# A change to a kernel

A Trainium2 kernel in raw Bass. Each change is traced through the code before it is run; then its result is given, and at the end why.

## The inputs

The reference program's inputs, by name, type and shape:

~~~text
L0_attn_x: float32 [16, 256, 128]
L0_attn_Wq: float32 [128, 128]
L0_attn_Wk: float32 [128, 128]
L0_attn_Wv: float32 [128, 128]
L0_attn_Wbeta: float32 [128, 4]
L0_attn_Wo: float32 [128, 128]
L0_attn_g_norm: float32 [32]
L0_ffn_W_r: float32 [128, 128]
L0_ffn_W_k: float32 [128, 128]
L0_ffn_W_v: float32 [128, 128]
L0_ffn_mu_r: float32 [128]
L0_ffn_mu_k: float32 [128]
L1_attn_Wq: float32 [8, 16, 128, 64]
L1_attn_bq: float32 [8, 16, 64]
L1_attn_Wk: float32 [8, 16, 128, 64]
L1_attn_bk: float32 [8, 16, 64]
L1_attn_Wv: float32 [8, 16, 128, 64]
L1_attn_bv: float32 [8, 16, 64]
L1_attn_Wo: float32 [8, 1024, 128]
L1_attn_bo: float32 [8, 128]
L1_attn_ln1_s: float32 [8, 128]
L1_attn_ln1_b: float32 [8, 128]
L1_attn_W1: float32 [8, 128, 512]
L1_attn_b1: float32 [8, 512]
L1_attn_W2: float32 [8, 512, 128]
L1_attn_b2: float32 [8, 128]
L1_attn_ln2_s: float32 [8, 128]
L1_attn_ln2_b: float32 [8, 128]
L1_ffn_weight: float32 [128, 128]
L1_ffn_ln_gamma: float32 [128]
L1_ffn_ln_beta: float32 [128]
L2_attn_Wq: float32 [128, 128]
L2_attn_bq: float32 [128]
L2_attn_Wk: float32 [128, 128]
L2_attn_bk: float32 [128]
L2_attn_Wv: float32 [128, 128]
L2_attn_bv: float32 [128]
L2_ffn_wi_w: float32 [512, 128]
L2_ffn_wo_w: float32 [128, 512]
L2_ffn_lora_As: float32 [8, 16, 128]
L2_ffn_lora_Bs: float32 [8, 512, 16]
L2_ffn_top_k_indices: int32 [2]
L2_ffn_top_k_values: float32 [2]
L3_attn_Wq: float32 [128, 128]
L3_attn_bq: float32 [128]
L3_attn_Wk: float32 [128, 128]
L3_attn_bk: float32 [128]
L3_attn_Wv: float32 [128, 128]
L3_attn_bv: float32 [128]
L3_attn_Wpos: float32 [128, 128]
L3_attn_Wout: float32 [128, 128]
L3_attn_bout: float32 [128]
L3_attn_u_bias: float32 [16, 8]
L3_attn_v_bias: float32 [16, 8]
L3_attn_ln_gamma: float32 [128]
L3_attn_ln_beta: float32 [128]
L3_ffn_w_gate: float32 [352, 128]
L3_ffn_w_up: float32 [352, 128]
L3_ffn_w_down: float32 [128, 352]
~~~

## The kernel

This version passes the check below. Parts that the changes do not touch are left out, as marked.

~~~python
import math
from contextlib import ExitStack
import concourse.bass as bass
import numpy as np
from concourse import mybir
F32 = mybir.dt.float32
I32 = mybir.dt.int32
BF16 = mybir.dt.bfloat16
ALU = mybir.AluOpType
ACT = mybir.ActivationFunctionType
AX = mybir.AxisListType
P = 128
B, T, D = 16, 256, 128
QT = 4
GT = QT * P
G = B * T // GT
NQ = GT // T
TQ = T // P
# ... lines 19 to 60 left out
class Ev:
    def __init__(self, sem, per=1, credit=0, base=0):
        self.sem, self.per, self.credit, self.base = sem, per, credit, base
    def wait(self, eng, t, k=None):
        eng.wait_ge(self.sem, t * self.per + ((self.per if k is None else k) + self.credit + self.base))
    def wait_free(self, eng, t, k=None):
        eng.wait_ge(self.sem, t * self.per + ((self.per if k is None else k) + self.base))
    def ended(self, groups):
        return self.base + self.credit + groups * self.per
    def grant(self, eng):
        eng.sem_inc(self.sem, self.credit)
class Step:
    def __init__(self, ev, at):
# ... lines 74 to 89 stand in the diff
            if low <= s - lag < high:
                fn(s - lag, (s - lag) % 2)
    opening()
    for layer in range(layers):
        parts = parts_of(layer)
        for s in range(G):
            if s < len(hooks):
                hooks[s](layer)
            slot(parts, s, -G if layer else 0, G)
    for s in range(G, G + 3):
        slot(parts, s, 0, G)
STAGES = ("ffn0", "attn0", "ffn0", "ffn1", "attn1", "ffn1", "ffn2", "attn2", "ffn2", "ffn3", "attn3", "ffn3")
def macaron(nc, A, out, stages=STAGES):
    ctx = ExitStack()
    with ctx:
# ... lines 105 to 109 left out
        evs, after_stage = {}, {"a0": "attn0", "f2": "ffn2"}
        def ev(name, per=1, credit=0, by=None, after=None):
            old = evs.get(after)
            if old:
                e = Ev(old.sem, per, credit, old.ended(G * stages.count(after_stage[after[:2]])) - credit)
# ... lines 115 to 121 left out
        taken = {}
        def stage_memory(stage):
# ... lines 124 to 140 left out
        stats = sb("stats", [P, 2, QT, 6])
# ... lines 142 to 163 left out
        x_written = ev("x_written", credit=2, by="vector")
        ln_stats = ev("ln_stats", per=2)
        ln_rstd = ev("ln_rstd", per=2)
        ln_applied = ev("ln_applied")
        xt_psum = ev("xt_psum", credit=2, by="tensor")
# ... lines 169 to 174 stand in the diff
                return g + n * G
            def stats_dve(g, u):
                if n:
                    x_written.wait(nc.vector, t(g) - G)
                elif isinstance(g, int) and g == 1:
                    nc.vector.wait_ge(loaded, 16)
                for q in range(QT):
                    last = nc.vector.bn_stats(stats[:, u, q, :], tile(g, q))
# ... lines 183 to 185 left out
                for q in range(QT):
                    last = nc.vector.bn_aggr(meanvar[:, u, q, :], stats[:, u, q, :])
                last.then_inc(ln_stats.sem, 1)
            def rstd_pool(g, u):
                ln_stats.wait(nc.gpsimd, t(g))
                apart(nc.gpsimd)
                nc.gpsimd.tensor_scalar(rstd[:, u, :], meanvar[:, u, :, 1], slope, offset, ALU.mult, ALU.add)\
# ... lines 193 to 196 left out
            def apply_dve(g, u):
# ... lines 198 to 209 left out
            def copy_act(g, u):
                xt_psum.wait(nc.scalar, t(g))
# ... lines 212 to 218 stand in the diff
        pos_dram = nc.dram_tensor("pos_dram", (2, 3, P, D), BF16, kind="Internal").ap()
        def gate(eng, n):
            if n:
                return lambda: x_written.wait(eng, n * G - 1)
            return None
# ... lines 224 to 231 left out
        used = set(stages)
        if "ffn0" in used:
            scratch = stage_memory("ffn0")
# ... lines 235 to 255 left out
        def ffn0(n, rep):
            stats_dve, rstd_pool, apply_dve, transpose_pe, copy_act = ln_steps(n, 1e-5)
            def rk_pe(g, u):
# ... lines 259 to 280 left out
            def v_pe(g, u):
# ... lines 282 to 287 left out
            def add_dve(g, u):
# ... lines 289 to 293 left out
                                        ALU.mult).then_inc(f0_mul.sem, 1)
# ... lines 295 to 303 stand in the diff
            w1 = load("w1", [P, P], A["L1_ffn_weight"])
# ... lines 305 to 324 left out
            def ffn1_weights_dve(dve):
                dve.wait_ge(f1_wall, 1)
                steps = [
                    lambda: nc.vector.tensor_scalar(w1s[:, 1:2], bank[:, 5, 2:3], 1.0 / (P * P), None, ALU.mult),
                    lambda: nc.vector.tensor_scalar(w1s[:, 2:3], w1s[:, 1:2], 1e-5, None, ALU.add),
                    lambda: nc.vector.reciprocal(w1s[:, 3:4], w1s[:, 2:3]),
                    lambda: nc.vector.tensor_scalar(w1q[:], w1[:], w1s[:, 3:4], MAGIC, ALU.mult, ALU.add),
# ... lines 332 to 334 left out
                for i, step in enumerate(steps):
                    step().then_inc(f1_wq, 1)
# ... lines 337 to 347 left out
        def ffn1(n, rep):
            stats_dve, rstd_pool, apply_dve, transpose_pe, _ = ln_steps(n, 1e-5, 1e-3)
# ... lines 350 to 376 left out
            def quant_dve(g, u):
# ... lines 378 to 384 left out
            def product_pe(g, u):
                s = g + rep * G
                f1_quant.wait(nc.tensor, s)
                x_written.wait_free(nc.tensor, g + n * G)
# ... lines 389 to 392 left out
            def add_dve(g, u):
                f1_psum.wait(nc.vector, g + rep * G)
                nc.vector.scalar_tensor_tensor(tiles(g), bank[:, 2 + u, :].rearrange("p (q d) -> p q d", q=QT),
                                               f1_s[:, 4:5], tiles(g), ALU.mult, ALU.add)\
                    .then_inc(x_written.sem, 1)
# ... lines 398 to 404 stand in the diff
            programs["scalar"].append(lambda e: over_groups(e, [(0, affine_act)], gate(e, n)))
        FF2, FB2, EXPERTS, RANK = 512, 4, 8, 16
        if "ffn2" in used:
            scratch = stage_memory("ffn2")
# ... lines 409 to 435 left out
            f2_relu0 = ev("f2_relu0", per=FB2)
# ... lines 437 to 462 left out
        def ffn2(n, rep):
            stats_dve, rstd_pool, apply_dve, transpose_pe, copy_act = ln_steps(n, 1e-5)
# ... lines 465 to 474 left out
            def relu_act(g, u):
                s = g + rep * G
                for f in range(FB2):
                    f2_up.wait(nc.scalar, s, f + 1)
                    nc.scalar.activation(f2_a[:, f % 2, :], bank[:, 2 + 2 * (f % 2), :], ACT.Relu)\
                        .then_inc(f2_relu0.sem, 1)
            def relu_dve(g, u):
                s = g + rep * G
                f2_psum.wait_free(nc.vector, s)
                for f in range(FB2):
# ... lines 485 to 488 left out
                    f2_relu0.wait(nc.vector, s, f + 1)
                    nc.vector.scalar_tensor_tensor(f2_h[:, u, f, :], f2_a[:, f % 2, :], topv[:, 0:1],
                                                   f2_b[:, f % 2, :], ALU.mult, ALU.add).then_inc(f2_sum.sem, 1)
            def down_pe(g, u):
                s = g + rep * G
                f2_sum.wait(nc.tensor, s)
                x_written.wait_free(nc.tensor, g + n * G)
# ... lines 496 to 501 left out
            def add_dve(g, u):
# ... lines 503 to 510 stand in the diff
            programs["scalar"].append(lambda e: over_groups(e, [(0, copy_act), (1, relu_act)], gate(e, n)))
# ... lines 512 to 514 left out
        def fp4_steps(src, dst, scale, inv, v, m, nb):
            blocks = lambda a: a.rearrange("p (n k) -> p n k", k=BLOCK)
            spread = lambda a: a.unsqueeze(2).to_broadcast([a.shape[0], nb, BLOCK])
            return [
# ... lines 519 to 525 left out
                lambda: nc.vector.tensor_tensor(v, v, m, ALU.add),
# ... lines 527 to 530 left out
        if "ffn3" in used:
            scratch = stage_memory("ffn3")
# ... lines 533 to 546 left out
            f3_nb = sb("f3_nb", [P, 2, QT])
# ... lines 548 to 557 left out
            f3_upc = scratch("f3_upc", [P, 2, QT, FF3])
            f3_xq = scratch("f3_xq", [P, 2, QT, D])
            f3_hq = scratch("f3_hq", [P, 2, QT, FF3])
            f3_hT = scratch("f3_hT", [P, 2, len(F3B), GT])
            f3_wstep = sem("f3_wstep")
            f3_bias = ev("f3_bias", per=2, after="f2_relu0")
            FP4_MADE = 8
            f3_xstep = ev("f3_xstep", per=FP4_MADE)
            f3_hstep = ev("f3_hstep", per=FP4_MADE)
            f3_xabs = ev("f3_xabs", after="f2_relu1")
            f3_habs = ev("f3_habs", after="f2_up")
# ... lines 569 to 577 left out
            def ffn3_weights_dve(dve, first, many):
                for j, (w, rows, cols) in list(enumerate(W_JOBS))[first:first + many]:
# ... lines 580 to 583 left out
                    for k, step in enumerate(steps):
                        step().then_inc(f3_wstep, 1)
                        dve.wait_ge(f3_wstep, j * FP4_STEPS + k + 1)
        def ffn3(n, rep):
            stats_dve, rstd_pool, _, _, copy_act = ln_steps(n, 1e-5)
            by_block = lambda a: a.rearrange("p (n k) -> p n k", k=BLOCK)
            spread = lambda a, nb: a.unsqueeze(2).to_broadcast([P, nb, BLOCK])
            def bias_pool(g, u):
                s = g + rep * G
                ln_rstd.wait(nc.gpsimd, g + n * G)
                nc.gpsimd.tensor_tensor(f3_nb[:, u, :], meanvar[:, u, :, 0], rstd[:, u, :], ALU.mult)\
                    .then_inc(f3_bias.sem, 1)
                f3_bias.wait(nc.gpsimd, s, 1)
                apart(nc.gpsimd)
                nc.gpsimd.tensor_scalar(f3_nb[:, u, :], f3_nb[:, u, :], -1.0, None, ALU.mult).then_inc(f3_bias.sem, 1)
            def apply_act(g, u):
                f3_bias.wait(nc.scalar, g + rep * G)
# ... lines 601 to 625 left out
            def x_round_dve(g, u):
# ... lines 627 to 643 left out
            def up_pe(qs):
                def fn(g, u):
                    s = g + rep * G
                    xt_ready.wait(nc.tensor, g + n * G)
                    if n and isinstance(g, int) and g == 0:
                        x_written.wait(nc.tensor, n * G - 1)
# ... lines 650 to 655 left out
            def silu_act(qs):
                def fn(g, u):
                    s = g + rep * G
                    if qs[0] == 0:
                        if n and isinstance(g, int) and g == 0:
                            x_written.wait(nc.scalar, n * G - 1)
# ... lines 662 to 701 left out
            def h_scale_dve(g, u):
# ... lines 703 to 708 left out
            def turn_pe(i):
                r0, rows = F3B[i]
                def fn(g, u):
# ... lines 712 to 714 left out
                    if i == 0:
                        x_written.wait(nc.tensor, g + n * G - 1)
# ... lines 717 to 723 left out
                def fn(g, u):
                    s = g + rep * G
                    if i == 0:
                        f3_psum.wait_free(nc.scalar, s)
                    f3_turned.wait(nc.scalar, s, i + 1)
                    nc.scalar.activation(f3_hT[0:rows, u, i, :], bank[0:rows, 6 + i % 2, :], ACT.Copy)\
                        .then_inc(f3_copied.sem, 1)
# ... lines 731 to 740 left out
            def add_dve(g, u):
# ... lines 742 to 750 stand in the diff
                    (2, turn_pe(2)), (2, down_pe)], gate(e, n)))
            programs["scalar"].append(lambda e: over_groups(
                e, [(2, copy_act), (2, silu_act((0, 1))), (4, copy_h_act(0)), (4, copy_h_act(1)),
                    (2, silu_act((2, 3))), (3, h_abs_act), (4, copy_h_act(2)), (1, x_abs_act), (0, apply_act)]))
        if "attn2" in used:
            scratch = stage_memory("attn2")
# ... lines 757 to 768 left out
            a2_rowr = sb("a2_rowr", [1, 2, P])
# ... lines 770 to 776 stand in the diff
            a2_sum = scratch("a2_sum", [P, 2, QT])
# ... lines 778 to 793 left out
            def rotated(dst, src):
# ... lines 795 to 797 left out
                nc.vector.tensor_tensor(b[:, :, :, 1], a[:, :, :, 1], a[:, :, :, 0], ALU.add).then_inc(a2_wstep, 1)
# ... lines 799 to 814 left out
        def attn2(n, rep):
            stats_dve, rstd_pool, _, _, _ = ln_steps(n, 1e-5)
# ... lines 817 to 820 left out
            def bias_pool(g):
# ... lines 822 to 830 left out
                nc.gpsimd.tensor_scalar(a2_nb[:, u, :], a2_nb[:, u, :], -1.0, None, ALU.mult).then_inc(a2_bias.sem, 1)
# ... lines 832 to 849 left out
            def proj_pe(g):
                u = g % 2
                xt_ready.wait(nc.tensor, g + n * G)
                if g == 0:
                    x_written.wait(nc.tensor, n * G - 1)
# ... lines 855 to 865 left out
            def rope_dve(g):
# ... lines 867 to 869 left out
                for i in range(2):
                    a2_proj.wait(nc.vector, g, i + 1)
                    nc.vector.scalar_tensor_tensor(
# ... lines 873 to 875 left out
                        ALU.add, ALU.mult).then_inc(a2_qkr.sem, 1)
            def values_dve(g):
# ... lines 878 to 880 left out
                nc.vector.tensor_tensor(a2_v[:, g % 3, :, :], bank[:, 4, :].rearrange("p (q d) -> p q d", q=QT),
                                        bv2[:].unsqueeze(1).to_broadcast([P, QT, D]), ALU.add).then_inc(a2_vr.sem, 1)
# ... lines 883 to 895 left out
                def fn(g):
                    a2_s.wait(nc.vector, g, b + 1)
                    if g >= 1:
                        a2_pr.wait(nc.vector, g - 1, b + 1)
                    nc.vector.tensor_reduce(a2_neg[:, b * TQ:(b + 1) * TQ],
                                            bank[:, 5 + b, :].rearrange("p (i t) -> p i t", i=TQ), AX.X, ALU.max,
                                            negate=True).then_inc(a2_negd.sem, 1)
# ... lines 903 to 927 left out
                def fn(g):
                    a2_t.wait(nc.scalar, g, b + 1)
                    if g >= 1:
                        a2_o.wait(nc.scalar, g - 1, b + 1)
                    nc.scalar.activation(a2_pT[:, b, :, :].rearrange("p j t -> p (j t)"), bank[:, 7, :], ACT.Copy)\
                        .then_inc(a2_tc.sem, 1)
                return fn
            def pv_pe(b):
                def fn(g):
                    a2_tc.wait(nc.tensor, g, b + 1)
                    a2_vr.wait(nc.tensor, g)
                    if b == 0:
                        x_written.wait(nc.tensor, g + n * G - 1)
# ... lines 941 to 947 left out
            def inverse_dve(g):
                a2_pr.wait(nc.vector, g)
                if g >= 2:
                    x_written.wait(nc.vector, g + n * G - 2)
                nc.vector.reciprocal(a2_inv[:, g % 2, :], a2_sum[:, g % 2, :]).then_inc(a2_invd.sem, 1)
            def add_dve(g):
                a2_o.wait(nc.vector, g)
                a2_invd.wait(nc.vector, g)
                for q in range(QT):
# ... lines 957 to 970 stand in the diff
                 (1, transpose_pe), (4, pv_pe(1))]))
# ... lines 972 to 975 left out
        if "attn0" in used:
            scratch = stage_memory("attn0")
# ... lines 978 to 1059 left out
        def attn0(n, rep):
            stats_dve, rstd_pool, apply_dve, transpose_pe, copy_act = ln_steps(n, 1e-5)
# ... lines 1062 to 1065 left out
            HEAD_ROWS = range(DK0 - 2, DK0 - 5, -1)
# ... lines 1067 to 1097 left out
            def squares_dve(g):
                a0_kept.wait(nc.vector, g)
                nc.vector.tensor_reduce(a0_rn[:], a0_sq.rearrange("p q (h k) -> p (q h) k", k=DK0),
                                        AX.X, ALU.add).then_inc(a0_ss.sem, 1)
# ... lines 1102 to 1289 left out
                def fn(g):
                    a0_p["x5"].wait(nc.scalar, g, b + 1)
                    src = first_bank(b).rearrange("p (s c) -> p s c", c=64)
                    for j in range(2):
                        last = nc.scalar.activation(a0_X5[blk(2 * j + 1), of_seq(b), blk(j)],
                                                    src[blk(2 * j), :, blk(j)], ACT.Copy)
                    last.then_inc(a0_c["x5"].sem, 1)
# ... lines 1297 to 1309 left out
                def fn(g):
                    a0_p["i21"].wait(nc.scalar, g, b + 1)
                    src = second_bank(b)[:, 0:TQ * H0 * DK0].rearrange("p (s c) -> p s c", c=DK0)
                    nc.scalar.activation(a0_I64[blk(1), of_seq(b), blk(0)], src[0:DK0, :, :], ACT.Copy, scale=-1.0)\
                        .then_inc(a0_c["i21"].sem, 1)
# ... lines 1315 to 1326 left out
                def fn(g):
                    a0_p["it5"].wait(nc.scalar, g, b + 1)
                    src = first_bank(b).rearrange("p (s c) -> p s c", c=64)
                    for j in range(2):
                        last = nc.scalar.activation(a0_It[blk(2 * j), of_seq(b), blk(2 * j + 1)],
                                                    src[blk(j), :, blk(j)], ACT.Copy, scale=-1.0)
                    last.then_inc(a0_c["it5"].sem, 1)
# ... lines 1334 to 1345 left out
                def fn(g):
                    a0_p["x6"].wait(nc.scalar, g, b + 1)
                    src = second_bank(b).rearrange("p (s c) -> p s c", c=64)
                    nc.scalar.activation(a0_X6[64:P, of_seq(b), :], src[0:64, :, :], ACT.Copy)\
                        .then_inc(a0_c["x6"].sem, 1)
                return fn
            def it6_pe(b):
                def fn(g):
                    a0_c["it5"].wait(nc.tensor, g, b + 1)
                    a0_c["x6"].wait(nc.tensor, g, b + 1)
                    for m, i in enumerate(each(b)):
                        last = nc.tensor.matmul(first_bank(b)[0:64, m * 64:(m + 1) * 64], a0_X6[:, i, :],
                                                a0_It[:, i, 64:P], start=True, stop=True)
                    last.then_inc(a0_p["it6"].sem, 1)
                return fn
            def it6_act(b):
                def fn(g):
                    a0_p["it6"].wait(nc.scalar, g, b + 1)
                    src = first_bank(b).rearrange("p (s c) -> p s c", c=64)
                    nc.scalar.activation(a0_It[0:64, of_seq(b), 64:P], src[0:64, :, :], ACT.Copy, scale=-1.0)\
                        .then_inc(a0_c["it6"].sem, 1)
# ... lines 1367 to 1382 left out
                def fn(g):
                    a0_p["e1" if c else "err"].wait(nc.scalar, g, b + 1)
                    if g >= 1 and not c:
                        a0_out.wait(nc.scalar, g - 1)
                    src = first_bank(b) if c else second_bank(b)
                    nc.scalar.activation(a0_err[:, b, c, :], src[:, 0:D], ACT.Copy)\
                        .then_inc(a0_c["e1" if c else "err"].sem, 1)
                return fn
            def state_pe(b):
                def fn(g):
                    a0_c["err"].wait(nc.tensor, g, b + 1)
                    nc.tensor.matmul(first_bank(b)[:, 0:D], a0_k[:, g % 2, b, :], a0_err[:, b, 0, :],
                                     start=True, stop=True).then_inc(a0_p["S"].sem, 1)
                return fn
            def state_act(b):
                def fn(g):
                    a0_p["S"].wait(nc.scalar, g, b + 1)
                    for h in range(H0):
                        last = nc.scalar.activation(a0_S[blk(h), b, blk(h)], first_bank(b)[blk(h), blk(h)], ACT.Copy)
                    last.then_inc(a0_c["S"].sem, 1)
                return fn
            def rest_pe(b):
                def fn(g):
                    q1 = b * TQ + 1
                    a0_c["S"].wait(nc.tensor, g, b + 1)
                    nc.tensor.matmul(second_bank(b)[:, 0:D], a0_T[:, g % 3, 2, q1 * P:(q1 + 1) * P], a0_S[:, b, :],
                                     start=True, stop=False)
                    nc.tensor.matmul(second_bank(b)[:, 0:D], NEG_IDENT, a0_vb[:, g % 2, q1, :],
                                     start=False, stop=True).then_inc(a0_p["r"].sem, 1)
                return fn
            def rest_act(b):
                def fn(g):
                    a0_p["r"].wait(nc.scalar, g, b + 1)
                    nc.scalar.activation(a0_r[:, b, :], second_bank(b)[:, 0:D], ACT.Copy, scale=-1.0)\
                        .then_inc(a0_c["r"].sem, 1)
# ... lines 1418 to 1446 left out
            def square_out_dve(g):
                a0_c["o"].wait(nc.vector, g)
                if g + 2 < G:
                    a0_sub.wait(nc.vector, g + 2, 2 * (DK0 - 2 - HEAD_ROWS[-1]) + 4)
                nc.vector.tensor_tensor(a0_os[:], a0_o[:], a0_o[:], ALU.mult).then_inc(a0_osq.sem, 1)
                a0_osq.wait(nc.vector, g, 1)
                nc.vector.tensor_reduce(a0_orn[:], by_head(a0_os[:]), AX.X, ALU.add).then_inc(a0_osq.sem, 1)
# ... lines 1454 to 1461 left out
            def norm_out_dve(g):
# ... lines 1463 to 1466 left out
            def out_turn_pe(g):
                a0_onorm.wait(nc.tensor, g)
                if g >= 1:
                    x_written.wait(nc.tensor, g - 1 + n * G)
# ... lines 1471 to 1484 left out
            def add_dve(g):
                a0_out.wait(nc.vector, g)
                nc.vector.tensor_tensor(tiles(g), bank[:, 1 - g % 2, :].rearrange("p (q d) -> p q d", q=QT), tiles(g),
                                        ALU.add).then_inc(x_written.sem, 1)
            with_parity = lambda fn: lambda g: fn(g, g % 2)
            def over_slots(parts):
                for s in range(G + 4):
                    for lag, fn in parts:
                        if 0 <= s - lag < G:
                            fn(s - lag)
            def both(step):
# ... lines 1496 to 1501 stand in the diff
                    if i >= 4:
# ... lines 1503 to 1527 left out
            def program_pe(e):
                if n:
                    x_written.wait(e, n * G - 1)
# ... lines 1531 to 1540 left out
            def program_act(e):
                over_slots(
# ... lines 1543 to 1546 left out
                    + [(0, with_parity(copy_act))] + both(lambda b: err_act(b, 1))
                    + [(2, heads_act(0, a0_zq))] + both(o_act))
            def program_dve(e):
                e.wait_ge(consts_loaded, 16 * (len(loads) - FIRST_LOADS))
                attn0_weights_dve(e)
                quantise = lambda first, many: (1, at_first(lambda: ffn3_weights_dve(e, first, many)))
# ... lines 1553 to 1559 stand in the diff
                for a in (a0_Z, a0_It, a0_I02, a0_I64, a0_X5, a0_X6, a0_S):
                    last = nc.gpsimd.memset(a[:], 0.0)
                last.then_inc(a0_zeroed, 1)
            def program_pool(e):
                over_slots([(0, with_parity(rstd_pool)), (0, at_first(clear_pool)), (4, out_pool), (1, unit_pool), (1, values_pool),
# ... lines 1565 to 1573 left out
        if "attn1" in used:
            scratch = stage_memory("attn1")
# ... lines 1576 to 1650 left out
        def attn1(n, rep):
            stats_dve, rstd_pool, apply_dve, transpose_pe, _ = ln_steps(n, 1e-5)
# ... lines 1653 to 1661 left out
            def weights_sync(sp):
# ... lines 1663 to 1683 left out
                if n:
                    x_written.wait(sp, n * G - 1)
# ... lines 1686 to 1696 left out
            def steps(layer):
# ... lines 1698 to 1780 left out
                    def fn(g, u):
                        lns[i]["applied"].wait(nc.tensor, turn(g))
                        for q in range(QT):
                            last = nc.tensor.transpose(bank[:, 0, q * P:(q + 1) * P], a1_xn[:, i, q, :], ident)
                        last.then_inc(lns[i]["back"].sem, 1)
# ... lines 1786 to 1876 left out
                    def fn(g, u):
                        t = turn(g)
                        a1_read["v"].wait(nc.gpsimd, t, i + 1)
                        nc.gpsimd.tensor_tensor(a1_kv[:, i % 4, :], a1_kv[:, i % 4, :], a1_kr[:, i % 4, :],
                                                ALU.mult)\
                            .then_inc(a1_ratio.sem, 1)
# ... lines 1883 to 1895 left out
                def norm_stats_dve(i):
                    def fn(g, u):
# ... lines 1898 to 1901 left out
                        last.then_inc(e["stats"].sem, 1)
                        e["stats"].wait(nc.vector, t, 1)
# ... lines 1904 to 1906 left out
                        last.then_inc(e["stats"].sem, 1)
                    return fn
                def norm_act(i):
                    def fn(g, u):
                        t, e = turn(g), lns[i]
                        e["rstd"].wait(nc.scalar, t)
                        for q in range(QT):
                            last = nc.scalar.activation(a1_xn[:, i, q, :], bank[:, 0, q * P:(q + 1) * P], ACT.Identity,
                                                        scale=a1_rs[:, i, q:q + 1], bias=a1_nm[:, i, q:q + 1])
                        last.then_inc(e["applied"].sem, 1)
# ... lines 1917 to 1938 left out
                def norm_rstd_pool(i):
                    def fn(g, u):
                        t, e = turn(g), lns[i]
                        e["stats"].wait(nc.gpsimd, t)
# ... lines 1943 to 1956 left out
                for w in range(NB1):
# ... lines 1958 to 2002 left out
                    if w == 2 and first_layer:
                        dve.append((-2, stats_dve))
                    if w == 3 and first_layer:
                        dve.append((-2, apply_dve))
# ... lines 2007 to 2012 left out
                    if w == 2 and first_layer:
                        pool.append((-2, rstd_pool))
# ... lines 2015 to 2021 left out
            def fin_pe(g, u):
                a1_f_copied.wait(nc.tensor, g)
                x_written.wait_free(nc.tensor, g + n * G)
                for q in range(QT):
# ... lines 2026 to 2031 stand in the diff
                                        ALU.add).then_inc(x_written.sem, 1)
            def program_pe(e):
                first_turn_pe(0, 0)
                if n:
                    x_written.wait(e, n * G - 1)
                over_layers(e, NL1, lambda layer: steps(layer)[0], NO_HOOKS)
                over_groups(e, [(0, fin_pe)])
            def program_act(e):
                if n:
                    x_written.wait(e, n * G - 1)
# ... lines 2042 to 2081 left out
            def program_dve(e):
                for step in (stats_dve, apply_dve):
                    for g in range(2):
                        step(g, g)
                def bias_qv(layer):
                    if layer:
                        a1_read["q"].wait(e, layer * G - 1)
                        a1_read["v"].wait(e, layer * G - 1)
                    nc.vector.tensor_copy(bq1[:], cols_qk[:, bass.ds((NL1 + layer) * NB1, NB1)])
# ... lines 2091 to 2097 stand in the diff
                over_layers(e, NL1, lambda layer: steps(layer)[3], NO_HOOKS)
                a1_zt.wait(e, NL1 * G - 1)
                over_groups(e, [(0, fin_pool)])
# ... lines 2101 to 2105 left out
        H3, DH3, ST, NS3 = 16, 8, 32, 4
# ... lines 2107 to 2109 left out
        if "attn3" in used:
            scratch = stage_memory("attn3")
            def half_scratch(name, shape):
                return scratch(name, shape[:-1] + [shape[-1] // 2]).bitcast(BF16)
# ... lines 2114 to 2130 left out
            a3_shift = sb("a3_shift", [P, H3])
            shift_row = sb("shift_row", [H3, D])
            shift_rest = sb("shift_rest", [H3, D])
            shift_split = sb("shift_split", [H3, 2, SPLITS, D], BF16)
            wqT3, wkT3, wvT3, woT3 = (sb(f"w3{k}T", [P, P]) for k in ("q", "k", "v", "out"))
            turns += [(w3["q"][:], [(wqT3[:], None)]), (w3["k"][:], [(wkT3[:], SC3)]),
                      (w3["v"][:], [(wvT3[:], None)]), (w3["out"][:], [(woT3[:], None)])]
# ... lines 2138 to 2145 stand in the diff
            a3_pT = scratch("a3_pT", [P, 8, TQ, T])
            a3_ng = scratch("a3_ng", [P, 4, TQ])
            a3_cT = scratch("a3_cT", [P, NQ, NS3, T])
            a3_inv = scratch("a3_inv", [P, TQ, H3])
            a3_cn = scratch("a3_cn", [P, TQ, D])
            a3_cnT = scratch("a3_cnT", [P, T])
            a3_split = half_scratch("a3_split", [P, 2, SPLITS, T])
            a3_rest = scratch("a3_rest", [P, 2, T])
            U3 = H3 * NQ
# ... lines 2155 to 2163 left out
            a3_qk_psum = ev("a3_qk_psum", per=NQ, after="a0_ss")
            a3_v_psum = ev("a3_v_psum", per=NQ, after="a0_rnd")
            a3_x1 = ev("a3_x1", per=2 * NQ, after="a0_proj")
            a3_r1 = ev("a3_r1", per=2 * NQ, after="a0_kept")
            a3_x2 = ev("a3_x2", per=2 * NQ, after="a0_turned")
            a3_x3 = ev("a3_x3", per=2 * NQ, credit=2, by="gpsimd", after="a0_act_step")
            a3_vc = ev("a3_vc", per=NQ, after="a0_unit")
# ... lines 2171 to 2248 left out
        def attn3(n, rep):
            stats_dve, rstd_pool, apply_dve, transpose_pe, _ = ln_steps(n, 1e-5, 1e-5)
# ... lines 2251 to 2257 left out
            def proj_pe(b):
                def fn(g, u):
                    s = g + rep * G
                    xt_ready.wait(nc.tensor, g + n * G)
# ... lines 2262 to 2268 stand in the diff
                        .then_inc(a3_qk_psum.sem, 1)
                    for j in range(TQ):
# ... lines 2271 to 2277 left out
                def fn(g, u):
                    s = g + rep * G
                    a3_qk_psum.wait(nc.scalar, s, b + 1)
                    for k in ks:
                        a3_kept[k].wait_free(nc.scalar, s, 16 * (b + 1))
                        nc.scalar.activation(a3_split[:, k, 0, :], cols(k), ACT.Identity, bias=b3[:, k:k + 1])\
                            .then_inc(a3_x1.sem, 1)
                return fn
            def rest_dve(b, ks):
                def fn(g, u):
                    s = g + rep * G
                    a3_x1.wait(nc.vector, s, 2 * (b + 1))
                    for k in ks:
                        a3_x3.wait_free(nc.vector, s, 2 * b + k + 1)
                        nc.vector.scalar_tensor_tensor(a3_rest[:, k, :], cols(k), b3[:, k:k + 1], a3_split[:, k, 0, :],
                                                       ALU.add, ALU.subtract).then_inc(a3_r1.sem, 1)
# ... lines 2294 to 2305 left out
            def pack_sync(b):
                def fn(g, u):
                    s = g + rep * G
                    a3_s.wait(nc.sync, s - 1, H3 * (b + 1))
# ... lines 2310 to 2326 left out
            def keys_out_act(b):
                def fn(g, u):
                    s = g + rep * G
                    a3_s.wait(nc.scalar, s - 1, H3 * (b + 1))
                    a3_x3.wait(nc.scalar, s, 2 * b + KK + 1)
                    apart(nc.scalar)
                    nc.scalar.dma_start(packed_dram[b, KK].rearrange("i p t -> p i t"), a3_split[:, KK, :, :])\
                        .then_inc(a3_kept[KK].sem, 16)
                return fn
            def keys_in_act(b):
                def fn(g, u):
                    s = g + rep * G
                    a3_kept[KK].wait(nc.scalar, s, 16 * (b + 1))
                    apart(nc.scalar)
                    packed = a3_qkp[:, b, KK, :, :].rearrange("r h t -> r (h t)")
                    nc.scalar.dma_start(packed[0:KP3], by_split(packed_dram[b, KK], T)).then_inc(a3_packed[b], 16)
                return fn
            def values_act(b):
                def fn(g, u):
                    s = g + rep * G
                    a3_v_psum.wait(nc.scalar, s, b + 1)
                    a3_pv.wait(nc.scalar, s - 1, H3 * (b + 1))
                    nc.scalar.activation(a3_v[:, b, :, :, 0:DH3].rearrange("p q h k -> p (q h) k"),
                                         home(u, b)[:, 0:TQ * D].rearrange("p (n k) -> p n k", k=DH3), ACT.Copy)\
                        .then_inc(a3_vc.sem, 1)
# ... lines 2352 to 2368 left out
                def fn(g, u):
                    s = g + rep * G
                    a3_A.wait(nc.vector, s, w + 1)
                    a3_rot.wait_free(nc.vector, s, w + 1)
                    nc.vector.tensor_tensor(a3_m[:, w % 2, :], bank[:, 4, :], table[:, C_COS:C_COS + 2 * T], ALU.mult)\
                        .then_inc(a3_mul.sem, 1)
                return fn
            def rot_pool(w):
                def fn(g, u):
                    s = g + rep * G
                    a3_mul.wait(nc.gpsimd, s, w + 1)
                    a3_s.wait(nc.gpsimd, s, w - 3)
                    nc.gpsimd.tensor_tensor(a3_R[:, w % 4, :], a3_m[:, w % 2, 0:T], a3_m[:, w % 2, T:2 * T], ALU.add)\
                        .then_inc(a3_rot.sem, 1)
# ... lines 2383 to 2398 left out
                def fn(g, u):
                    s = g + rep * G
                    a3_s.wait(nc.vector, s, w + 1)
                    nc.vector.tensor_reduce(a3_ng[:, w % 4, :], bank[:, 6 + w % 2, :].rearrange("p (i t) -> p i t", i=TQ),
                                            AX.X, ALU.max, negate=True).then_inc(a3_neg.sem, 1)
# ... lines 2404 to 2425 left out
            def copy_act(w):
                def fn(g, u):
                    s = g + rep * G
                    a3_turned.wait(nc.scalar, s, w + 1)
                    a3_pv.wait(nc.scalar, s, w - 7)
                    nc.scalar.activation(a3_pT[:, w % 8, :, :].rearrange("p j t -> p (j t)"), bank[:, 2, :], ACT.Copy)\
                        .then_inc(a3_copied.sem, 1)
# ... lines 2433 to 2451 left out
                def fn(g, u):
                    s = g + rep * G
                    a3_pv.wait(nc.scalar, s, w + 1)
                    nc.scalar.activation(a3_cT[:, b, i, :], bank[:, 3, 0:T], ACT.Copy)\
                        .then_inc(a3_ctx.sem, 1)
# ... lines 2457 to 2490 left out
                def fn(g, u):
                    s = g + rep * G
                    a3_normed.wait(nc.tensor, s, b + 1)
                    for j in range(TQ):
                        last = nc.tensor.transpose(home(u, b, tail=True)[:, j * P:(j + 1) * P], a3_cn[:, j, :], ident)
                    last.then_inc(a3_again.sem, 1)
                return fn
            def again_act(b):
                def fn(g, u):
                    s = g + rep * G
                    a3_again.wait(nc.scalar, s, b + 1)
                    nc.scalar.activation(a3_cnT[:], home(u, b, tail=True)[:, 0:T], ACT.Identity, bias=bcol3[:, 4:5])\
                        .then_inc(a3_acopied.sem, 1)
# ... lines 2504 to 2515 left out
            def add_dve(b):
                def fn(g, u):
                    a3_out.wait(nc.vector, g + rep * G, b + 1)
                    at = x[:, bass.ds(g * QT + b * TQ, TQ), :]
                    nc.vector.tensor_tensor(at, bank[:, 5, 0:T].rearrange("p (q d) -> p q d", q=TQ), at, ALU.add)\
                        .then_inc(x_written.sem if b else a3_half.sem, 1)
# ... lines 2522 to 2525 left out
            for w in range(U3):
# ... lines 2527 to 2549 left out
                if v == 13:
                    dve.append((behind[0], add_dve(behind[1])))
                for at, fn in ((6, stats_dve), (10, apply_dve)):
# ... lines 2553 to 2556 left out
                of(act, copy_act, w - 2)
# ... lines 2558 to 2570 left out
                    pool.append((ahead[0], split_pool(ahead[1], v - 3)))
                if w == 7:
# ... lines 2573 to 2579 stand in the diff
                    last = nc.gpsimd.memset(a3_qkp[64:P, b, QQ, :, :], 1.0)
                last.then_inc(a3_cleared, 1)
                e.wait_ge(a3_cleared, 3 * rep + 2)
                nc.gpsimd.memset(a3_v[:, :, :, :, DH3:DH3 + 1], 1.0).then_inc(a3_cleared, 1)
                over_groups(e, pool)
            def program_act(e):
                e.wait_ge(a3_cleared, 3 * rep + 3)
                e.wait_ge(a3_w, 1)
# ... lines 2588 to 2594 stand in the diff
            def program_sync(e):
                for g in range(G):
# ... lines 2597 to 2603 left out
        emit = {"ffn0": ffn0, "ffn1": ffn1, "ffn2": ffn2, "ffn3": ffn3, "attn2": attn2, "attn3": attn3, "attn0": attn0, "attn1": attn1}
        reps = {}
        for n, name in enumerate(stages):
# ... lines 2607 to 2610 left out
        def grant(eng, name):
            for by, e in grants:
                if by == name:
                    e.grant(eng)
        with nc.Block() as block:
            @block.sync
            def _(sp):
# ... lines 2618 to 2626 left out
                for g in range(G):
                    x_written.wait(sp, (len(stages) - 1) * G + g)
# ... lines 2629 to 2644 left out
            def _(dve):
# ... lines 2646 to 2649 left out
                nc.vector.tensor_scalar(mu1[:], mu[:], -1.0, 1.0, ALU.mult, ALU.add).then_inc(mu1_done, 1)
# ... lines 2651 to 2693 left out
~~~

## The check

Each version is built for the chip and then run in the instruction-level simulator with its race detector on. The run must end, and the outputs must be finite and agree with the reference within bounds. A version can fail by a data race, a semaphore race, a deadlock, NaN or inf, wrong values, a read of memory that it has not written, or a refusal by the build. The simulator fills memory that was never written with NaN and refuses most reads of bytes that still belong to an earlier tile.

## Change 1, to the kernel above

~~~diff
--- before.py
+++ after.py
@@ -74,16 +74,18 @@
         self.sem, self.ev, self.at = ev.sem, ev, at
     def wait(self, eng, t, b=None):
         self.ev.wait(eng, t, self.at[(b or len(self.at)) - 1])
-def over_groups(eng, parts, gate=None, opening=None):
+def over_groups(eng, parts, gate=None, opening=None, closing=None, gate_at=1):
     most = max(lag for lag, _ in parts)
     if opening:
         opening()
     for s in range(G + most):
-        if s == most and gate:
+        if s == min(gate_at, most) and gate:
             gate()
         for lag, fn in parts:
             if 0 <= s - lag < G:
                 fn(s - lag, (s - lag) % 2)
+        if closing:
+            closing(G + most - 1 - s)
 def over_layers(eng, layers, parts_of, hooks, opening=lambda: None):
     def slot(parts, s, low, high):
         for lag, fn in parts:
@@ -169,6 +171,19 @@
         xt_ready = ev("xt_ready", credit=2, by="scalar")
         def apart(eng):
             eng.sem_inc(passed[eng.engine], 1)
+        begun, early = set(), {}
+        def once(name, n, fn):
+            def step(g, u):
+                if (name, n, g) not in begun:
+                    begun.add((name, n, g))
+                    fn(g, u)
+            early[n, name] = step
+            return step
+        def begin_early(n, name):
+            one_only = name == "apply" and stages[n + 1:n + 2] == ("attn0",)
+            for g in range(1 if one_only else 2):
+                if (n + 1, name) in early:
+                    early[n + 1, name](g, g)
         def ln_steps(n, eps, again=None):
             slope, offset = (1.0, eps) if again is None else (1.0 + again, eps * again)
             def t(g):
@@ -212,7 +227,7 @@
                 nc.scalar.activation(xT[:, u, :, 1:1 + T],
                                      bank[:, u, :].rearrange("p (s t) -> p s t", s=NQ), ACT.Copy)\
                     .then_inc(xt_ready.sem, 1)
-            return stats_dve, rstd_pool, apply_dve, transpose_pe, copy_act
+            return once("stats", n, stats_dve), rstd_pool, once("apply", n, apply_dve), transpose_pe, copy_act
         programs = {"tensor": [], "vector": [], "scalar": [], "gpsimd": [], "sync": []}
         shift_dram = nc.dram_tensor("shift_dram", (2, 3, 16, D), BF16, kind="Internal").ap()
         packed_dram = nc.dram_tensor("packed_dram", (NQ, 2, 3, P, T), BF16, kind="Internal").ap()
@@ -295,9 +310,14 @@
                 f0_mul.wait(nc.vector, s)
                 nc.vector.scalar_tensor_tensor(tiles(g), rv, 0.5, tiles(g), ALU.mult, ALU.add)\
                     .then_inc(x_written.sem, 1)
-            programs["vector"].append(lambda e: over_groups(e, [(0, stats_dve), (1, apply_dve), (4, add_dve)]))
+            def closing(left):
+                if left in (1, 2):
+                    begin_early(n, "stats" if left == 2 else "apply")
+            programs["vector"].append(lambda e: over_groups(e, [(0, stats_dve), (1, apply_dve), (4, add_dve)],
+                                                            closing=closing))
             programs["gpsimd"].append(lambda e: over_groups(e, [(0, rstd_pool)]))
-            programs["tensor"].append(lambda e: over_groups(e, [(0, transpose_pe), (1, rk_pe), (2, v_pe)], gate(e, n)))
+            programs["tensor"].append(lambda e: over_groups(e, [(0, transpose_pe), (1, rk_pe), (2, v_pe)], gate(e, n),
+                                                            gate_at=0))
             programs["scalar"].append(lambda e: over_groups(e, [(0, copy_act), (1, act)], gate(e, n)))
         if "ffn1" in used:
             scratch = stage_memory("ffn1")
@@ -398,7 +418,8 @@
             programs["vector"] += [
                 lambda e: over_groups(e, [(0, stats_dve), (1, apply_dve), (2, max_dve)]),
                 scale_dve,
-                lambda e: over_groups(e, [(0, quant_dve), (2, add_dve)])]
+                lambda e: over_groups(e, [(0, quant_dve), (2, add_dve)],
+                                      closing=lambda left: begin_early(n, "stats") if left == 1 else None)]
             programs["gpsimd"].append(lambda e: over_groups(e, [(0, rstd_pool)]))
             programs["tensor"] += [lambda e: over_groups(e, [(0, transpose_pe)]), scale_pe,
                                    lambda e: over_groups(e, [(0, product_pe)], gate(e, n))]
@@ -503,8 +524,11 @@
                 f2_psum.wait(nc.vector, g + rep * G)
                 nc.vector.scalar_tensor_tensor(tiles(g), bank[:, 6 + u, :].rearrange("p (q d) -> p q d", q=QT),
                                                0.5, tiles(g), ALU.mult, ALU.add).then_inc(x_written.sem, 1)
+            def closing(left):
+                if left in (1, 2):
+                    begin_early(n, "stats" if left == 2 else "apply")
             programs["vector"].append(lambda e: over_groups(
-                e, [(0, stats_dve), (1, apply_dve), (3, relu_dve), (4, add_dve)]))
+                e, [(0, stats_dve), (1, apply_dve), (3, relu_dve), (4, add_dve)], closing=closing))
             programs["gpsimd"].append(lambda e: over_groups(e, [(0, rstd_pool)]))
             programs["tensor"].append(lambda e: over_groups(
                 e, [(0, transpose_pe), (1, up_pe), (2, down_pe)], gate(e, n)))
@@ -742,9 +766,14 @@
                 f3_psum.wait(nc.vector, g + rep * G)
                 nc.vector.scalar_tensor_tensor(tiles(g), bank[:, 7, :].rearrange("p (q d) -> p q d", q=QT),
                                                0.5, tiles(g), ALU.mult, ALU.add).then_inc(x_written.sem, 1)
+            early.pop((n, "apply"))
+            def closing(left):
+                if left == 1:
+                    begin_early(n, "stats")
+                    begin_early(n, "apply")
             programs["vector"].append(lambda e: over_groups(
                 e, [(3, h_product_dve), (0, stats_dve), (3, h_norm_dve), (1, x_norm_dve), (3, h_round_dve),
-                    (1, x_round_dve), (4, add_dve), (3, h_scale_dve)]))
+                    (1, x_round_dve), (4, add_dve), (3, h_scale_dve)], closing=closing))
             programs["gpsimd"].append(lambda e: over_groups(e, [(0, rstd_pool), (0, bias_pool)]))
             programs["tensor"].append(lambda e: over_groups(
                 e, [(0, transpose_pe), (0, up_pe((0, 1))), (2, turn_pe(0)), (2, turn_pe(1)), (0, up_pe((2, 3))),
@@ -770,7 +799,7 @@
             a2_b = sb("a2_b", [P, 2])
             turns += [(wq2[:], [(a2_w[:, 0, :], SC2)]), (wk2a[:], [(a2_w[:, 1, :], None)]),
                       (wv2[:], [(a2_wv[:], None)])]
-            a2_nb = scratch("a2_nb", [P, 2, QT])
+            a2_nb = f3_nb
             a2_qk = scratch("a2_qk", [P, 2, 2, GT])
             a2_v = scratch("a2_v", [P, 3, QT, D])
             a2_neg = scratch("a2_neg", [P, QT])
@@ -957,14 +986,17 @@
                     last = nc.vector.scalar_tensor_tensor(tile(g, q), bank[:, 1, q * D:(q + 1) * D],
                                                           a2_inv[:, g % 2, q:q + 1], tile(g, q), ALU.mult, ALU.add)
                 last.then_inc(x_written.sem, 1)
+            early.pop((n, "apply"))
             def over_slots(parts):
                 for s in range(G + 5):
                     for lag, fn in parts:
                         if 0 <= s - lag < G:
                             fn(s - lag)
+            def begin_next(name):
+                return lambda g: begin_early(n, name) if g == G - 1 else None
             programs["vector"].append(lambda e: over_slots(
                 [(3, max_dve(0)), (3, max_dve(1)), (5, add_dve), (0, first_stats_dve), (2, rope_dve), (2, values_dve),
-                 (3, inverse_dve)]))
+                 (3, inverse_dve), (3, begin_next("stats")), (4, begin_next("apply"))]))
             programs["gpsimd"].append(lambda e: over_slots([(0, bias_pool)]))
             programs["tensor"].append(lambda e: over_slots(
                 [(3, scores_pe(0)), (3, scores_pe(1)), (4, turn_pe(0)), (2, proj_pe), (4, turn_pe(1)), (4, pv_pe(0)),
@@ -1496,6 +1528,8 @@
                 return [(3, step(b)) for b in range(NQ)]
             def at_first(fn):
                 return lambda g: fn() if g == 0 else None
+            def at_last(fn):
+                return lambda g: fn() if g == G - 1 else None
             def turns_pe():
                 nc.tensor.wait_ge(f3_wstep, FP4_STEPS * len(W_JOBS))
                 for i, (src, _) in enumerate(turns[FIRST_TURNS:]):
@@ -1553,7 +1587,8 @@
                 rows = lambda first, last: (2, substitute_dve(range(first, last - 1, -1)))
                 over_slots(
                     [(0, with_parity(stats_dve)), (3, mask_dve), (2, substitute_dve(HEAD_ROWS)), (3, turn_blocks_dve),
-                     (4, square_out_dve), (1, squares_dve), quantise(0, 2), rows(HEAD_ROWS[-1] - 1, 22), (4, norm_out_dve), rows(21, 15),
+                     (4, square_out_dve), (1, squares_dve), quantise(0, 2), rows(HEAD_ROWS[-1] - 1, 22), (4, norm_out_dve),
+                     (4, at_last(lambda: begin_early(n, "stats"))), (4, at_last(lambda: begin_early(n, "apply"))), rows(21, 15),
                      (1, unit_dve), (0, with_parity(apply_dve)), rows(14, 5), quantise(2, 3), (1, diag_dve), quantise(5, 2), (1, at_first(sums_dve)), rows(4, 0), (2, at_first(weights_dve)), (4, add_dve)])
             def clear_pool():
                 x_written.wait(nc.gpsimd, n * G - 1)
@@ -2026,6 +2061,8 @@
                     last = nc.tensor.transpose(bank[:, 2 + u, q * P:(q + 1) * P], a1_fin[:, u, q * P:(q + 1) * P],
                                                ident)
                 last.then_inc(a1_f_turned.sem, 1)
+            def begin_next(name):
+                return lambda g, u: begin_early(n, name) if g == 0 else None
             def fin_dve(g, u):
                 a1_f_turned.wait(nc.vector, g)
                 nc.vector.tensor_tensor(tiles(g), bank[:, 2 + u, :].rearrange("p (q d) -> p q d", q=QT), tiles(g),
@@ -2091,7 +2128,7 @@
                     nc.vector.tensor_copy(bv1[:], cols_v1[:, bass.ds(layer * NB1, NB1)]).then_inc(a1_bias_own, 1)
                     e.wait_ge(a1_bias_own, layer + 1)
                 over_layers(e, NL1, lambda layer: steps(layer)[2], [bias_qv])
-                over_groups(e, [(0, fin_dve)])
+                over_groups(e, [(0, fin_dve), (4, begin_next("stats")), (6, begin_next("apply"))])
             def program_pool(e):
                 for g in range(2):
                     rstd_pool(g, g)
@@ -2138,8 +2175,10 @@
             pos_split = sb("pos_split", [P, 2, SPLITS, D], BF16)
             pos_rest = sb("pos_rest", [P, D])
             a3_pos = sb("a3_pos", [KA3, 2, H3, D], BF16)
-            a3_qkp = half_scratch("a3_qkp", [P, NQ, 2, H3, T])
-            a3_v = scratch("a3_v", [P, NQ, TQ, H3, ST])
+            taken["attn3 cleared"] = taken["ffn3"]
+            cleared = stage_memory("attn3 cleared")
+            a3_qkp = cleared("a3_qkp", [P, NQ, 2, H3, T // 2]).bitcast(BF16)
+            a3_v = cleared("a3_v", [P, NQ, TQ, H3, ST])
             a3_m = scratch("a3_m", [P, 2, 2 * T])
             a3_R = scratch("a3_R", [P, 4, T])
             a3_p = scratch("a3_p", [P, 4, TQ, T])
@@ -2262,7 +2301,7 @@
                     if b:
                         a3_half.wait_free(nc.tensor, s)
                     else:
-                        x_written.wait(nc.tensor, g + n * G - 2)
+                        x_written.wait(nc.tensor, g + n * G - (2 if g else 1))
                     moving = xT[:, u, b, 1:1 + T]
                     nc.tensor.matmul(bank[:, 5, 0:T], wqT3[:], moving, start=True, stop=True)
                     nc.tensor.matmul(bank[:, 5, T:2 * T], wkT3[:], moving, start=True, stop=True)\
@@ -2573,7 +2612,7 @@
                     pool.append((0, rstd_pool))
             def program_pool(e):
                 if n:
-                    x_written.wait(e, n * G - 1)
+                    x_written.wait(e, (n - 1) * G)
                 nc.gpsimd.memset(a3_v[:], 0.0).then_inc(a3_cleared, 1)
                 e.wait_ge(a3_cleared, 3 * rep + 1)
                 for b in range(NQ):
@@ -2588,7 +2627,7 @@
                 over_groups(e, act)
             def program_dve(e):
                 e.wait_ge(a3_w, 1)
-                over_groups(e, dve)
+                over_groups(e, dve, closing=lambda left: begin_early(n, "stats") if left == 1 else None)
             def program_pe(e):
                 e.wait_ge(a3_pos_loaded, 16 * 4)
                 over_groups(e, pe)
~~~

### Trace

1. The hunks in order.
 - `over_groups` gains `closing` and moves the gate from `s == most` to `s == min(gate_at, most)`.
 - `once`/`begin_early` let the vector queue issue the next stage's stats and apply for groups 0 and 1. Only `attn0` is limited to one apply.
 - ffn0, ffn1, ffn2, ffn3, attn2, attn0, attn1 and attn3 each call `begin_early` near their last adds. ffn0 also sets its tensor gate at 0.
 - ffn3 and attn2 pop their own early apply.
 - `a2_nb` becomes `f3_nb`.
 - `a3_qkp` and `a3_v` move to memory starting at `taken["ffn3"]`.
 - attn3's first projection wait becomes `n*G-1`, and its Pool wait becomes `(n - 1) * G`.

2. Numbers. G = 4096/512 = 8. Stages are n = 0..11, with ffn3 at 9, attn3 at 10 and ffn3 at 11. `x_written` has per=1 and credit=2, so `wait(t)` is `>= t+3` and `wait_free(t)` is `>= t+1`, which means group t-2.

3. ffn0's closing. `left` = 8+4-1-s, so stats run at s=9 and apply at s=10. The last own apply was at s=8, so no later own vector step needs `meanvar[:, u]`. The early stats wait for groups 0 and 1 of this stage, added at s=4 and 5. That closes on the queue's own order.

4. Does the moved gate expose a PSUM bank? attn2's add reads `bank[:, 1, ...]`. ffn2's transpose of group 0 takes bank 0, judging by `copy_act` reading `bank[:, u, :]`. Group 1 takes bank 1 and now sits behind the gate at s=1. attn0's last add reads `bank[:, 1 - g % 2, :]`, bank 0 for g=7, and ffn0 therefore gates at 0. ffn1 adds from 2+u, ffn2 from 6+u and ffn3 from 7, none of them bank 0 or 1. No collision found there; the Trainium skill's PSUM page makes any same-bank overlap of two engines an error, so this mattered.

5. attn0 entered from ffn0. Its Pool list is `(0, rstd_pool), (0, at_first(clear_pool))`, and `clear_pool` waits `x_written.wait(nc.gpsimd, n * G - 1)`. rstd(1) comes after that wait, so an early apply(1) would block the last add. `one_only` issues apply(0) alone, and rstd(0) precedes the clear. Closed by `range(1 if one_only else 2)`.

6. attn1 to ffn1. Apply is begun at s=6 after `fin_dve(6)`. Pool must first pass `fin_pool(7)`. `fin_pe` waits `wait_free`, an add two groups back, already done. No cycle is visible.

7. attn2 to ffn2: stats at s=10, apply at s=11. attn2's Pool has only `bias_pool`, complete through group 7 by then. `f3_nb` is `sb("f3_nb", [P, 2, QT])`, the same shape as the old `a2_nb`, outside stage scratch and written by `bias_pool` before use. ffn2 to attn2 and ffn2 to ffn3 start stats only, since apply is popped while the stages are built.

8. ffn1 to attn1 has stats only, at s=8, after add(6). attn3 to ffn3 likewise; its remaining vector work is the tail adds.

9. attn3's moved memory. Pool now clears `a3_v` once `x_written >= 72+3`, which is ffn3's group 0, so stage 8 is finished. ffn3's scratch lies below the new start. Whether attn3's other scratch (48,288 bytes per partition in the printed lines, if SPLITS is 3) stays below `taken["ffn3"]` depends on lines left out.

10. ffn3 (n=9) to attn3. most=4, so `left == 1` is s=10. Vector has issued add(6), h_scale(7), then stats(0), stats(1), apply(0), apply(1) of n=10, and only then s=11 with add(7). Question: can Pool deliver rstd(1) before add(7)? The initial Pool wait for 75 is met. The memsets depend only on `a3_cleared`.

11. Then comes `over_groups(e, pool)`. The list is built over w = 0..31, with `pool.append((0, rstd_pool))` under `if w == 7`. At s=0 rstd(0) is issued at w=7. rstd(1) is issued only at s=1, after every s=0 part and the s=1 parts with w<7.

12. Which Pool parts stand between? The lags of `ahead` are left out, but the waits outline them. `proj_pe(0)` of group g waits for add(g-2), while `proj_pe(1)` waits for the first half of g-1. The packing for b waits `a3_s` of group s-1 up to `H3*(b+1)`. So projection b=0 of g overlaps the second half of group g-1's units, and b=1 overlaps the next slot's first half. With stats at 6, rstd at 7 and apply at 10 in the first half, the natural lags are ahead (0,0) for w>=16, ahead (1,1) for w<16, and units at lag 1.

13. Under those lags, Pool meets `split_pool` of group 0 at s=0 around w=19, and `rot_pool(0..)` of group 0 at s=1, all before rstd(1). `rot_pool` waits `a3_mul`, incremented by attn3's vector program. `split_pool` consumes remainders whose chain starts at `proj_pe(0)`, and for g=0 that now waits `x_written` for group `n*G - 1` = 79, i.e. ffn3's add(7).

14. The cycle: add(7) stands behind apply(1) on the vector queue, and apply(1) needs rstd(1). rstd(1) stands behind split/rot of group 0, which needs the projection or attn3's vector work. Both of those need add(7) and the end of ffn3's vector program. The Trainium skill's PSUM page calls the VectorE and GpSimdE queues strict FIFO, so nothing passes the blocked instruction.

15. Correction to the certainty of step 12: units at lag 2 with ahead at lag 1 would satisfy the same relative waits, and rstd(1) would then come before them. The printed lines do not exclude that. `one_only` names `attn0` alone, so nothing printed limits attn3 to one apply.

16. Weighing. The early starts elsewhere appear ordered. The weak place is apply(1) of attn3 inside ffn3, where the likely lags give a circular wait on every schedule. Overlap of the moved attn3 memory ranks behind it. The forecast is a hang entering attn3, with a pass remaining possible if the hidden lags are one larger.

Verdict before the run: it deadlocks (chance of passing: 45 in 100).

### Result

The version failed with a semaphore race.

~~~text
SemaphoreRace: DVE (I-30345) waits for semaphore $135 f2_relu0 >= 61, which can be met by Activation (I-42163) (incremented it to 61) and also by Pool (I-49781) (incremented it to 63): on hardware the wait may pass after either.
~~~

## Trying a fix

`f3_bias` takes over the semaphore of `f2_relu0`. With `per=FB2` and two ffn2 stages of 8 groups its base is 64. The DVE wait for 61 is `relu_dve` of s=15, f=0 (15*4+1); Activation's 61 is `relu_act`; Pool's 63 comes from ffn3's `bias_pool`, before ffn2 has counted to 64. ffn2's `begin_early(n, "stats")` under `left in (1, 2)` set it off: it issues ffn3's statistics at s=9, while `relu_dve(7)` stands at s=10. Previously those statistics followed the last add. A repair can order the first bias after ffn2. Waiting for the last `x_written` also covers `f3_xabs` and `f3_habs`, which inherit `f2_relu1` and `f2_up`; waiting for 64 would cover `f2_relu0` alone. Statistics and rstd(0) stay early.

~~~diff
--- before.py
+++ after.py
@@ -614,4 +614,6 @@
             spread = lambda a, nb: a.unsqueeze(2).to_broadcast([P, nb, BLOCK])
             def bias_pool(g, u):
+                if g == 0:
+                    x_written.wait(nc.gpsimd, n * G - 1)
                 s = g + rep * G
                 ln_rstd.wait(nc.gpsimd, g + n * G)
~~~

The last ffn2 add follows every relu wait on the vector queue, so Pool's first increment now comes after them all. No new cycle is visible: ffn2's last adds need nothing that Pool issues after this wait, and ffn3 begins no early apply. The larger risk is a hidden second fault: steps 10 to 15 of the trace describe a likely deadlock entering attn3, which depends on left-out lags and is untouched here. Chance of passing: 50 in 100.

The patched version deadlocked.

~~~text
DeadlockException: Deadlock detected!
simulate(): machine quiescent with 21 timeline(s) still parked — deadlock:
  Core 0: DVE waits for PL, PL waits for DVE.
  Core 0: DVE is stuck at I-30754 (EventSemaphore, just before kernel.py:216): ln_rstd (Sem113) is 162 and must be >= 164. PL I-49920 (TensorScalarPtr, kernel.py:207) would add 1, but comes 33 instructions after I-49869, where PL is stuck; 29 more instructions would add to it.
  Core 0: PL is stuck at I-49869 (EventSemaphore, just before kernel.py:2342): a0_kept (Sem168) is 32 and must be >= 33. DVE I-30764 (TensorScalarPtr, kernel.py:2333) would add 1, but comes 7 instructions after I-30754, where DVE is stuck; 31 more instructions would add to it.
[cut]
~~~

### A second try, on top of the first

The run shows the first fault gone; a second one, which it hid, now shows. DVE wants `ln_rstd` >= 164, that is 81*2+2: `apply_dve` of group 1 in n=10, begun early by ffn3's closing. It is at 162, so rstd(0) is done. Pool is parked on `a0_kept` >= 33, likely in `split_pool`: that semaphore is `a3_r1`, and its first increment comes from `rest_dve`, behind the early apply on the vector queue. rstd(1) stands 33 instructions behind Pool's wait. This is the circle of steps 10 to 14. The `one_only` line set it off by naming `attn0` alone. A repair has to keep apply(1) out of ffn3; `one_only` is the one place that limits it, and apply(0) stays early. The message is cut after two waits.

~~~diff
--- before.py
+++ after.py
@@ -181,5 +181,5 @@
             return step
         def begin_early(n, name):
-            one_only = name == "apply" and stages[n + 1:n + 2] == ("attn0",)
+            one_only = name == "apply" and stages[n + 1:n + 2] in (("attn0",), ("attn3",))
             for g in range(1 if one_only else 2):
                 if (n + 1, name) in early:
~~~

With apply(1) back in attn3's own list, ffn3's vector queue waits only for rstd(0), which the message shows done. Add(7) and `rest_dve` can then follow, releasing Pool on the way to rstd(1). `once` still issues the remaining apply exactly once. The edit adds no count or memory. What remains untested is behind this point: the moved `a3_qkp` and `a3_v`, and the last ffn3 after its early statistics. Chance of passing: 72 in 100.

The patched version passed the check.

The pass confirms the pair of edits: both faults are cured, with more order than the shared count needs; neither was run on a chip. Given up are the overlap of the first bias, and of rstd(1) and the second bias behind it on Pool's queue, with the stage's end, also in ffn3's second run, and the early apply(1).

The first try's "would cover `f2_relu0` alone" is false: `relu_act` waits for `f2_up` first. "ffn3 begins no early apply" is false: its closing begins attn3's. "A repair has to keep apply(1) out of ffn3" is too strong: Pool could instead issue rstd(1) ahead of its blocked wait, as attn1's `program_pool` does for its first two groups. `split_pool` was a guess: the Pool line that the message names is among the lines left out.

## Why change 1 failed

The message gives the first rule: a wait must not be reachable by different increments, unless the uncounted one is ordered after the wait or after the counted ones. ffn3's place behind ffn2's whole vector list supplied that order.

On a chip Pool's first increment (its next step waits for 65) could let `relu_dve` read `f2_a` before ScalarE has written it, giving wrong values (not run). The Trainium skill's overview says that engines synchronize only through semaphores, so the code settles harm.

The second rule concerns in-order queues: a step begun early may wait only for work that needs nothing behind it on its own queue. Before the change, apply(1) stood in attn3's own list, behind ffn3's last add.

The trace in hindsight. Step 7 went wrong. It noted that ffn2 to ffn3 "start stats only" and treated that as harmless, checking buffers but not what the early stats release on Pool. ffn3's `(0, rstd_pool), (0, bias_pool)` was printed, as was `after="f2_relu0"` on `f3_bias`. Comparing slot 9 with slot 10 shows the overlap. Step 16's "The early starts elsewhere appear ordered" repeats the error.

Steps 10 to 14 forecast a hang from attn3's early apply(1). The first message did not settle it; the second run bears it out, and the circle is absent from the patched version. Step 15's alternative, that larger lags might let rstd(1) come first, is refuted by Pool's place in that run. Its "nothing printed limits attn3 to one apply" was right for the failing version. So the verdict named a real fault, but not the one reported first. The byte total in step 9 recounts correctly. Step 4 states the bank rule too broadly: a collision needs the same 32-partition quadrant as well as the same bank.

To carry over. When a change starts a later stage's step early, follow which other engines that step releases. For each semaphore they increment, such as one taken over with `after=`, check that the increment is ordered after each wait that does not count it, or after the increments which that wait counts. Check too that what the early step waits for needs nothing behind it on its own queue.
